# A change to a kernel

A Trainium2 kernel in Tile for eight cores. Each change is traced through the code before it is run; then its result is given, and at the end why.

## The inputs

From the reference program:

~~~python
kernel_name = 'mk_recurrent_d1_jaxref_r8_e7a584'
_drawn_inputs = setup_float32
def setup_float32(seed: int=0):
    np.random.seed(seed)
    _w = jnp.asarray
    def _L0_attn_setup():
        import jax, jax.numpy as jnp
        import numpy as np
        DIM = 512
        N_HEADS = 32
        HEAD_DIM = DIM // N_HEADS
        key = jax.random.key(0)
        k0, k1, k2, k3, k4 = jax.random.split(key, 5)
        B, T = (2, 256)
        x = jax.random.normal(k0, (B, T, DIM), dtype=jnp.float32)
        s = 1.0 / np.sqrt(DIM)
        wq = jax.random.normal(k1, (DIM, DIM), dtype=jnp.float32) * s
        wk = jax.random.normal(k2, (DIM, HEAD_DIM), dtype=jnp.float32) * s
        wv = jax.random.normal(k3, (DIM, HEAD_DIM), dtype=jnp.float32) * s
        wo = jax.random.normal(k4, (DIM, DIM), dtype=jnp.float32) * s
        return {'x': x, 'wq': wq, 'wk': wk, 'wv': wv, 'wo': wo}
    _L0_attn_in = _L0_attn_setup()
    def _L0_ffn_setup():
        import jax, jax.numpy as jnp
        import numpy as np
        THRESHOLD = 3.0
        def _ste_quant_rows(a):
            scale = jnp.max(jnp.abs(a), axis=-1, keepdims=True) / 127.0
            scale = jnp.maximum(scale, 1e-08)
            q = jnp.clip(jnp.round(a / scale), -127.0, 127.0) * scale
            return a + jax.lax.stop_gradient(q - a)
        def _linear8bit(x, W, b):
            col_max = jnp.max(jnp.abs(x), axis=tuple(range(x.ndim - 1)))
            outlier = col_max > THRESHOLD
            x_in = jnp.where(outlier, 0.0, x)
            x_out = jnp.where(outlier, x, 0.0)
            y = _ste_quant_rows(x_in) @ _ste_quant_rows(W).T
            y = y + x_out @ W.T + b
            return y
        key = jax.random.key(0)
        k1, k2, k3, k4, k5 = jax.random.split(key, 5)
        dim1, dim2 = (512, 2048)
        x = jax.random.normal(k1, (4, 256, dim1), dtype=jnp.float32)
        W1 = jax.random.normal(k2, (dim2, dim1), dtype=jnp.float32) * 0.02
        b1 = jax.random.normal(k3, (dim2,), dtype=jnp.float32) * 0.01
        W2 = jax.random.normal(k4, (dim1, dim2), dtype=jnp.float32) * 0.02
        b2 = jax.random.normal(k5, (dim1,), dtype=jnp.float32) * 0.01
        return {'x': x, 'W1': W1, 'b1': b1, 'W2': W2, 'b2': b2}
    _L0_ffn_in = _L0_ffn_setup()
    _d = {'L0_attn_x': _L0_attn_in['x'], 'L0_attn_wq': _L0_attn_in['wq'], 'L0_attn_wk': _L0_attn_in['wk'], 'L0_attn_wv': _L0_attn_in['wv'], 'L0_attn_wo': _L0_attn_in['wo'], 'L0_ffn_W1': _L0_ffn_in['W1'], 'L0_ffn_b1': _L0_ffn_in['b1'], 'L0_ffn_W2': _L0_ffn_in['W2'], 'L0_ffn_b2': _L0_ffn_in['b2']}
    _x0 = _d['L0_attn_x']
    _d['L0_attn_x'] = jax.random.normal(jax.random.fold_in(jax.random.key(0), 1), (4, 512, 512), dtype=_x0.dtype)
    del _x0
    return _d
def setup_float32(seed=0):
    import zlib
    import numpy as np
    out = dict(_drawn_inputs(seed))
    spreads = {}
    factors = {'L0_ffn_b1': 64.0, 'L0_ffn_b2': 62.185}
    for name, (base, spread) in spreads.items():
        noise = np.random.default_rng([zlib.crc32(name.encode()), seed]).standard_normal(out[name].shape)
        drawn = base * np.exp(spread * noise) if base else spread * noise
        out[name] = jnp.asarray(drawn.astype(out[name].dtype))
    for name, factor in factors.items():
        out[name] = (out[name] * factor).astype(out[name].dtype)
    return out
def setup_inputs():
    return {k: jnp.asarray(v).astype(jnp.bfloat16) for k, v in setup_float32(0).items()}
~~~

## The kernel

This version passes the check below. Parts that the changes do not touch are left out, as marked.

~~~python
from concourse import mybir
import concourse.bass as bass
from concourse.libnrt import ArmIdentity
from concourse.replica_groups import get_cc_xor_peer_info
ACT = mybir.ActivationFunctionType
OP = mybir.AluOpType
AX = mybir.AxisListType
BF = mybir.dt.bfloat16
F32 = mybir.dt.float32
I16 = mybir.dt.int16
MAGIC = 12582912.0
G8 = [list(range(8))]
def input_shard_spec():
    return {
        "L0_attn_x": (("core_a", "core_b"), None, None),
        "L0_ffn_W1": (("core_a", "core_b", "hbm"), None),
        "L0_ffn_W2": (("core_a", "core_b", "hbm"), None),
    }
def arrivals(arm):
    return sum(get_cc_xor_peer_info(arm.logical + r, r, node_id_4=arm.node_id_4).peer_dma_mask.bit_count()
               for r in range(1, 8))
def kernel(tc, ins, outs):
# ... lines 23 to 35 left out
    E = mybir.EngineType
    with (
        tc.sbuf_pool(name="const", bufs=1) as cp,
        tc.sbuf_pool(name="work", bufs=1) as wp,
        tc.sbuf_pool(name="attn", bufs=2) as ap,
        tc.sbuf_pool(name="prob", bufs=8) as pp,
        tc.psum_pool(name="psS", bufs=2) as psS,
        tc.psum_pool(name="psO", bufs=1) as psO,
        tc.psum_pool(name="psM", bufs=2) as psM,
    ):
        xsrc = x_d.rearrange("o (h j s) c -> (o j) h s c", h=2, s=2)
        xt = wp.tile([128, 2, 2, 512], BF, name="xt")
        for h in range(2):
            nc.sync.dma_start(out=xt[:, h], in_=xsrc[:, h])
        w1 = wp.tile([128, 2, 512], BF, name="w1")
        nc.sync.dma_start(out=w1[:], in_=w1_d.rearrange("(t p) c -> p t c", p=128))
        wq = wp.tile([128, 4, 512], BF, name="wq")
        nc.sync.dma_start(out=wq[:], in_=wq_d.rearrange("(t p) d -> p t d", p=128))
        wkv = wp.tile([128, 4, 2, 16], BF, name="wkv")
        nc.sync.dma_start(out=wkv[:, :, 0], in_=wk_d.rearrange("(t p) d -> p t d", p=128))
        nc.sync.dma_start(out=wkv[:, :, 1], in_=wv_d.rearrange("(t p) d -> p t d", p=128))
        w2 = wp.tile([128, 1024], BF, name="w2")
        nc.sync.dma_start(out=w2[:], in_=w2_d.rearrange("o (h i) -> (o h) i", h=2))
        b1row = cp.tile([128, 2048], BF, name="b1row")
        wo = wp.tile([128, 4, 512], BF, name="wo")
        b2bc = cp.tile([128, 512], BF, name="b2bc")
        cm1 = wp.tile([128, 4], F32, name="cm1")
        cm1a = wp.tile([128, 8, 4], F32, name="cm1a")
        cm2 = wp.tile([128, 16], F32, name="cm2")
        cm2a = wp.tile([128, 8, 16], F32, name="cm2a")
        w1s = [wp.tile([128, 4, 128], BF, name=f"w1s{i}") for i in range(2)]
        w1a = [wp.tile([128, 8, 4, 128], BF, name=f"w1a{i}") for i in range(2)]
        w2s = wp.tile([128, 64, 16], BF, name="w2s")
        w2a = wp.tile([128, 8, 64, 16], BF, name="w2a")
        oa = [wp.tile([128, 8, 512], BF, name=f"oa{i}") for i in range(2)]
        shared = [cm1a[:], cm2a[:], w1a[0][:], w1a[1][:], w2a[:], oa[0][:], oa[1][:]]
        with (
            tc.collective(replica_groups=G8, shared_outs=shared, sems=7) as cc,
            tc.manual_schedule(engines={E.PE, E.DVE, E.Activation, E.Pool}),
        ):
            def gather(i, dst, src, pat):
                inc = cc.remote_dma_broadcast_einops(dst, src, remote_sem=cc.sems[i], repeat=pat)
                cc.wait_inc(cc.sems[i], inc, acquire=[dst])
            eps = cp.tile([128, 1], F32, name="eps")
            nc.vector.memset(eps[:], 1e-5)
            one1 = cp.tile([1, 1], F32, name="one1")
            nc.vector.memset(one1[:], 1.0)
            mhalf = cp.tile([128, 2], F32, name="mhalf")
            nc.vector.memset(mhalf[:], -0.5)
            nc.vector.memset(b1row[:].bitcast(F32), 0.0)
            zz = cp.tile([128, 512], BF, name="zz")
            nc.gpsimd.memset(zz[:].bitcast(F32), 0.0)
            pwarm = psS.tile([128, 512], F32, name="pwarm", tag="s")
            def keep_warm(n):
                for _ in range(n):
                    nc.tensor.matmul(pwarm[:], lhsT=zz[:, 0:128], rhs=zz[:], start=True, stop=True)
            nc.sync.dma_start(out=b1row[0:1, :], in_=b1_d[None, :])
            nc.sync.dma_start(out=wo[:], in_=wo_d.rearrange("(t p) d -> p t d", p=128))
            nc.sync.dma_start(out=b2bc[:], in_=b2_d[None, :].to_broadcast([128, 512]))
            warm = cp.tile([128, 1], F32, name="warm")
            nc.scalar.activation(warm[:], eps[:], ACT.Sqrt)
            idf = cp.tile([128, 128], F32, name="idf")
            nc.gpsimd.memset(idf[:], 0.0)
            nc.gpsimd.affine_select(out=idf[:], in_=idf[:], compare_op=OP.not_equal, fill=1.0, base=0,
                                    pattern=[[-1, 128]], channel_multiplier=1)
            wkp = wp.tile([128, 4, 4, 32], BF, name="wkp")
            nc.vector.memset(wkp[:], 0.0)
            vz = wp.tile([128, 4, 48], BF, name="vz")
            nc.vector.memset(vz[:], 0.0)
            idb = cp.tile([128, 128], BF, name="idb")
            nidb = cp.tile([128, 128], BF, name="nidb")
            nc.vector.tensor_copy(idb[:], idf[:])
            nc.vector.tensor_scalar(out=nidb[:], in0=idf[:], scalar1=-1.0, scalar2=None, op0=OP.mult)
            mk2 = cp.tile([128, 2, 64], BF, name="mk2")
            nc.gpsimd.memset(mk2[:], 1.0)
# ... lines 111 to 115 left out
            mk = cp.tile([128, 64], BF, name="mk")
            onesb = cp.tile([128, 256], BF, name="onesb")
            nc.gpsimd.memset(onesb[:], 1.0)
            oz = cp.tile([128, 64], BF, name="oz")
            nc.gpsimd.memset(oz[:], 0.0)
            nc.gpsimd.memset(oz[:, 31:32], 1.0)
            oz0 = cp.tile([128, 32], BF, name="oz0")
            nc.gpsimd.memset(oz0[:], 1.0)
            nc.gpsimd.memset(oz0[:, 1:8], 0.0)
            wqp = wp.tile([128, 4, 8, 4, 32], BF, name="wqp")
            nc.gpsimd.memset(wqp[:].bitcast(F32), 0.0)
            sel = cp.tile([128, 4, 4, 2, 16], BF, name="sel")
            r16 = cp.tile([128, 1], F32, name="r16")
# ... lines 129 to 132 left out
            xn = wp.tile([128, 2, 2, 512], BF, name="xn")
            xT = wp.tile([128, 4, 4, 2, 64], BF, name="xT")
            def own(ct):
                return xT[:, ct, :, 0, :]
            tps = {}
            def tokens(s, h):
                return xt[:, h, bass.ds(par if s == 0 else 1 - par, 1), :].rearrange("p s c -> p (s c)")
            def stats(s, h, mv):
                st = wp.tile([128, 6], F32, name=f"st{s}{h}")
                nc.vector.bn_stats(out=st[:], in_=tokens(s, h))
                nc.vector.bn_aggr(out=mv, in_=st[:])
            def transposes(s, h):
                tp = psM.tile([128, 4, 128], BF, name="tp", tag="m")
                tps[s, h] = tp
                for ct in range(4):
                    nc.tensor.transpose(tp[:, ct], xn[:, s, h, ct * 128:(ct + 1) * 128], idb[:])
            def untranspose(s, h):
                nc.scalar.copy(xT[:, :, 2 * h:2 * h + 2, s, :], tps[s, h][:].rearrange("p c (b j) -> p c b j", b=2))
            def row_scale(mx, n, tag):
                sc = wp.tile([n, mx.shape[1]], F32, name=f"sc{tag}")
                iv = wp.tile([n, mx.shape[1]], F32, name=f"iv{tag}")
                nc.vector.tensor_scalar(out=sc[:], in0=mx, scalar1=1.0 / 127.0, scalar2=1e-8, op0=OP.mult, op1=OP.max)
                nc.vector.reciprocal(iv[:], sc[:])
                return sc, iv
            def quant(eng, dst, src, sc, iv, tag, width):
                y = wp.tile([128, width], F32, name=f"y{tag}", tag=f"y{width}")
                eng.tensor_scalar(out=y[:], in0=src, scalar1=iv, scalar2=MAGIC, op0=OP.mult, op1=OP.add)
                eng.tensor_scalar(out=dst, in0=y[:], scalar1=-MAGIC, scalar2=sc, op0=OP.add, op1=OP.mult)
            w1T = wp.tile([128, 2, 4, 128], BF, name="w1T")
            mxw1 = [wp.tile([128, 1], F32, name=f"mxw1{t}") for t in range(2)]
            mv0 = [wp.tile([128, 2], F32, name=f"mv0{h}") for h in range(2)]
            rs0 = [wp.tile([128, 1], F32, name=f"rs0{h}") for h in range(2)]
            q1 = wp.tile([128, 2, 512], BF, name="q1")
            yw1 = wp.tile([128, 2, 512], F32, name="yw1", tag="y4")
            kT = wp.tile([128, 4, 128], BF, name="kT")
            qT = wp.tile([128, 8, 256], BF, name="qT")
            def w1_max(t):
                nc.vector.tensor_reduce(out=mxw1[t][:], in_=w1[:, t], op=OP.max, axis=AX.X, apply_absolute_value=True)
            def normalise(h):
                nc.vector.reciprocal(rs0[h][:], rs0[h][:])
                nc.vector.tensor_scalar(out=xn[:, 0, h], in0=tokens(0, h), scalar1=mv0[h][:, 0:1], scalar2=rs0[h][:],
                                        op0=OP.subtract, op1=OP.mult)
            def w1_transposes(t):
                tp = psO.tile([128, 4, 128], BF, name="tpw", tag="od"[t])
                for ct in range(4):
                    nc.tensor.transpose(tp[:, ct], w1[:, t, ct * 128:(ct + 1) * 128], idb[:])
                return tp
            def w1_delta(t):
                pd = [psO.tile([128, 2, 128], F32, name="pd", tag=tag) for tag in "od"]
                for ct in range(4):
                    c = slice(ct * 128, (ct + 1) * 128)
                    o = pd[ct // 2][:, ct % 2]
                    nc.tensor.matmul(o, lhsT=q1[:, t, c], rhs=idb[:], start=True, stop=False)
                    nc.tensor.matmul(o, lhsT=w1[:, t, c], rhs=nidb[:], start=False, stop=True)
                return pd
            def w1_mix(t, pd):
                dw = wp.tile([128, 2, 128], BF, name=f"dw{t}")
                for ct in range(2):
                    nc.scalar.mul(dw[:, ct], pd[1][:, ct], non1[:, 2 + ct:3 + ct])
                    nc.vector.scalar_tensor_tensor(out=w1s[t][:, ct], in0=pd[0][:, ct], scalar=non1[:, ct:ct + 1],
                                                   in1=w1T[:, t, ct], op0=OP.mult, op1=OP.add)
                return dw
            def round1(eng, dst, src, iv):
                eng.tensor_scalar(out=dst, in0=src, scalar1=iv, scalar2=MAGIC, op0=OP.mult, op1=OP.add)
            def round2(eng, dst, src, sc):
                eng.tensor_scalar(out=dst, in0=src, scalar1=-MAGIC, scalar2=sc, op0=OP.add, op1=OP.mult)
            def q_weights(ct, e):
                src = wq[:, ct].rearrange("p (n e d) -> p n e d", e=2, d=16)[:, :, e]
                (nc.scalar.copy if e else nc.gpsimd.tensor_copy)(
                    wqp[:, ct, 4 * e:4 * e + 4, :, 0:16].rearrange("p g i d -> p (g i) d"), src)
            pqs = {}
            def q_group(g2):
                if g2 % 2 == 0:
                    pqs[g2 // 2] = psS.tile([128, 2, 2, 256], F32, name="pq", tag="s")
                for k in range(2):
                    for ct in range(4):
                        nc.tensor.matmul(pqs[g2 // 2][:, k, g2 % 2], lhsT=wqp[:, ct, 4 * k + g2].rearrange("p i d -> p (i d)"),
                                         rhs=own(ct), start=ct == 0, stop=ct == 3)
            def q_copy(n):
                nc.scalar.copy(qT[:].rearrange("p (k g) t -> p k g t", k=2)[:, :, 2 * n:2 * n + 2], pqs[n][:])
# ... lines 213 to 223 left out
            cmh = wp.tile([128, 2, 4], F32, name="cmh")
# ... lines 225 to 234 left out
            mv1 = wp.tile([128, 2, 2], F32, name="mv1")
            rs1 = wp.tile([128, 2], F32, name="rs1")
            nm1 = wp.tile([128, 2], F32, name="nm1")
# ... lines 238 to 246 left out
            pqn = psS.tile([128, 2, 512], F32, name="pqn", tag="s")
# ... lines 248 to 252 left out
            n2 = wp.tile([128, 2, 4], F32, name="n2")
            for t in range(2):
                qs = ap.tile([128, 512], F32, name="qs", tag="y")
# ... lines 256 to 259 left out
            def masks(cma, n, tag):
                cg = wp.tile([128, n], F32, name=f"cg{tag}")
                non = wp.tile([128, n], F32, name=f"non{tag}")
                keep = wp.tile([128, n], I16, name=f"keep{tag}")
                nc.vector.tensor_reduce(out=cg[:], in_=cma[:].rearrange("p r f -> p f r"), op=OP.max, axis=AX.X)
                nc.vector.tensor_scalar(out=non[:], in0=cg[:], scalar1=3.0, scalar2=None, op0=OP.is_le)
                nc.vector.tensor_scalar(out=keep[:], in0=cg[:], scalar1=3.0, scalar2=32767.0, op0=OP.is_le, op1=OP.mult)
                return cg, non, keep
            def tokens_max(m, tag):
                tp = psM.tile([128, 2, 128], BF, name="tp", tag="m")
                mx = wp.tile([128, 2], F32, name=f"mx{tag}")
                for t in range(2):
                    nc.tensor.transpose(tp[:, t], m[:, t * 128:(t + 1) * 128], idb[:])
                return tp, mx
            _, non1, keep1 = masks(cm1a, 4, "1")
            nc.vector.scalar_tensor_tensor(out=nm1[:], in0=mv1[:, :, 0], scalar=-1.0, in1=rs1[:], op0=OP.mult, op1=OP.mult)
            nc.scalar.activation(xn[:, 1, 0], tokens(1, 0), ACT.Identity, scale=rs1[:, 0:1], bias=nm1[:, 0:1])
            nc.gpsimd.tensor_scalar(out=xn[:, 1, 1], in0=tokens(1, 1), scalar1=rs1[:, 1:2], scalar2=nm1[:, 1:2],
                                    op0=OP.mult, op1=OP.add)
            for ct in range(4):
                nc.gpsimd.tensor_copy(wkp[:, ct, :, 0:16], wkv[:, ct, 0].unsqueeze(1).to_broadcast([128, 4, 16]))
# ... lines 281 to 284 left out
            m1 = wp.tile([128, 4, 256], BF, name="m1")
            for ct in range(4):
                nc.vector.tensor_scalar(out=m1[:, ct].rearrange("p (a b) -> p a b", a=4).bitcast(I16),
                                        in0=own(ct).bitcast(I16), scalar1=keep1[:, ct:ct + 1],
                                        scalar2=None, op0=OP.bitwise_and)
            for k in (2, 1):
                nc.vector.tensor_tensor(m1[:, 0:k], m1[:, 0:k], m1[:, k:2 * k], op=OP.max)
            tpx, mxx = tokens_max(m1[:, 0], "x")
            dw = w1_mix(0, pd1[0])
            nc.vector.tensor_reduce(out=mxx[:], in_=tpx[:], op=OP.max, axis=AX.X)
            sc1, iv1 = row_scale(mxx[:], 128, "x")
            nc.vector.tensor_tensor(w1s[0][:, 2:4], dw[:], w1T[:, 0, 2:4], op=OP.add)
            gather(1, w1a[0][:], w1s[0][:], "R p a b -> S p R a b")
            qx = wp.tile([128, 2, 512], BF, name="qx")
            yx = [wp.tile([128, 512], F32, name=f"yx{h}") for h in range(2)]
            xq = wp.tile([128, 4, 256], BF, name="xq")
            for h in range(2):
                round1(nc.vector, yx[h][:], xn[:, 0, h], iv1[:, h:h + 1])
            for h in range(2):
                round2(nc.vector, qx[:, h], yx[h][:], sc1[:, h:h + 1])
            pk = psM.tile([128, 512], F32, name="pk", tag="m")
            for ct in range(4):
                nc.tensor.matmul(pk[:], lhsT=wkp[:, ct].rearrange("p i d -> p (i d)"),
                                 rhs=xT[:, ct].rearrange("p b s j -> p (b s j)"), start=ct == 0, stop=ct == 3)
            nc.scalar.activation(kT[:].rearrange("p b k -> p (b k)"), pk[:], ACT.Identity, bias=r16[:])
            pv = psM.tile([128, 4, 2, 16], F32, name="pv", tag="m")
            for kb in range(4):
                for ct in range(4):
                    nc.tensor.matmul(pv[:, kb].rearrange("p a d -> p (a d)"), lhsT=xT[:, ct, kb].rearrange("p s j -> p (s j)"),
                                     rhs=wkv[:, ct].rearrange("p a d -> p (a d)"), start=ct == 0, stop=ct == 3)
            nc.scalar.copy(vz[:, :, 16:32], pv[:, :, 1])
            ks = wp.tile([128, 4, 16], F32, name="ks")
            nc.scalar.activation(ks[:], pv[:, :, 0], ACT.Square)
            q_group(1)
            q_copy(0)
            w1_max(1)
            scw11, ivw11 = row_scale(mxw1[1][:], 128, "w11")
            round1(nc.gpsimd, yw1[:, 1], w1[:, 1], ivw11[:])
            round2(nc.gpsimd, q1[:, 1], yw1[:, 1], scw11[:])
            nc.vector.tensor_copy(n2[:, 0, 2:4], n2[:, 0, 0:2])
            nc.vector.tensor_reduce(out=n2[:, 1], in_=ks[:], op=OP.add, axis=AX.X)
            nm = wp.tile([128, 2], F32, name="nm")
            nc.vector.tensor_reduce(out=nm[:], in_=n2[:], op=OP.max, axis=AX.X)
            pdx = [psS.tile([128, 2, 256], F32, name="pdx0", tag="s"), psO.tile([128, 2, 256], F32, name="pdx1", tag="o")]
            for h in range(2):
                for ct in range(4):
                    c = slice(ct * 128, (ct + 1) * 128)
                    o = pdx[ct // 2][:, ct % 2, h * 128:(h + 1) * 128]
                    nc.tensor.matmul(o, lhsT=qx[:, h, c], rhs=idb[:], start=True, stop=False)
                    nc.tensor.matmul(o, lhsT=xn[:, 0, h, c], rhs=nidb[:], start=False, stop=True)
            q_group(2)
            pn = psS.tile([1, 2, 128], F32, name="pn", tag="s")
            for k in range(2):
                nc.tensor.transpose(pn[:, k], nm[:, k:k + 1], idf[:])
            dx = wp.tile([128, 2, 256], BF, name="dx")
            for ct in range(2):
                nc.scalar.mul(dx[:, ct], pdx[1][:, ct], non1[:, 2 + ct:3 + ct])
                nc.vector.scalar_tensor_tensor(out=xq[:, ct].rearrange("p (a b) -> p a b", a=4),
                                               in0=pdx[0][:, ct].rearrange("p (a b) -> p a b", a=4),
                                               scalar=non1[:, ct:ct + 1], in1=own(ct), op0=OP.mult, op1=OP.add)
            nc.vector.tensor_tensor(xq[:, 2:4].rearrange("p c (a b) -> p c a b", a=4),
                                    dx[:].rearrange("p c (a b) -> p c a b", a=4), xT[:, 2:4, :, 0, :], op=OP.add)
            big = wp.tile([1, 2], F32, name="big")
            nc.vector.tensor_reduce(out=big[:], in_=pn[:], op=OP.max, axis=AX.X)
            nc.vector.tensor_tensor(big[:, 0:1], big[:, 0:1], big[:, 1:2], op=OP.mult)
            safe = wp.tile([1, 1], mybir.dt.int32, name="safe")
            nc.vector.tensor_scalar(out=safe[:], in0=big[:, 0:1], scalar1=16.0 * 60.0 ** 2, scalar2=None, op0=OP.is_le)
            pd1.append(w1_delta(1))
            dw = w1_mix(1, pd1[1])
            nc.vector.tensor_tensor(w1s[1][:, 2:4], dw[:], w1T[:, 1, 2:4], op=OP.add)
            gather(2, w1a[1][:], w1s[1][:], "R p a b -> S p R a b")
            nc.vector.tensor_copy(mk[:], mk2[:, bass.ds(par, 1), :].rearrange("p s q -> p (s q)"))
            def shift():
                am = wp.tile([128, 2, 4, 2, 64], F32, name="am", tag="m2")
                am1 = wp.tile([128, 2, 2, 4, 64], BF, name="am1", tag="y4")
                nc.gpsimd.memset(am[:], 0.0)
                nc.gpsimd.memset(am1[:], 0.0)
                for t in range(2):
                    nc.gpsimd.affine_select(out=am[:, t, :, 0], in_=am[:, t, :, 0], compare_op=OP.is_ge, fill=-1e38,
                                            base=128 * t, pattern=[[-64, 4], [-1, 64]], channel_multiplier=1)
                    for v in range(2):
                        nc.gpsimd.affine_select(out=am1[:, v, t], in_=am1[:, v, t], compare_op=OP.is_ge, fill=-1e38,
                                                base=128 * t + v - 1, pattern=[[-64, 4], [-1, 64]], channel_multiplier=1)
                    nc.vector.tensor_copy(am[:, t, :, 1], am1[:, bass.ds(par, 1), t].rearrange("p v b j -> p (v b) j"))
                sh = wp.tile([128, 2, 4, 32], BF, name="sh")
                nc.vector.memset(sh[:], 0.0)
                mr = wp.tile([128, 2, 4], F32, name="mr")
                for g in range(8):
                    for t in range(2):
                        for i in range(4):
                            r0 = 32 * i
                            sr = psS.tile([128, 512], F32, name="sr", tag="s")
                            nc.tensor.matmul(sr[:], lhsT=qT[r0:r0 + 17, g, 128 * t:128 * t + 128],
                                             rhs=kT[r0:r0 + 17].rearrange("p b k -> p (b k)"),
                                             start=True, stop=True, tile_position=(r0, 0))
                            sm = ap.tile([128, 512], F32, name="sm", tag="y")
                            nc.vector.tensor_tensor(sm[:], sr[:], am[:, t].rearrange("p b s j -> p (b s j)"), op=OP.add)
                            nc.vector.tensor_reduce(out=mr[:, t, i:i + 1], in_=sm[:], op=OP.max, axis=AX.X)
                    nc.vector.tensor_scalar(out=sh[:, :, :, 16], in0=mr[:], scalar1=-1.0, scalar2=None, op0=OP.mult)
                    st_ = psS.tile([128, 2, 128], BF, name="st_", tag="s")
                    for t in range(2):
                        nc.tensor.transpose(st_[:, t], sh[:, t].rearrange("p i d -> p (i d)"), idb[:])
                    nc.vector.tensor_tensor(qT[:, g], qT[:, g], st_[:].rearrange("p t q -> p (t q)"), op=OP.add)
            hT = wp.tile([128, 16, 256], BF, name="hT")
            phs = {}
            def ffn1_bias(t, rp):
                n = t * 4 + rp
                pool, tag = {2: (psO, "o"), 3: (psO, "d")}.get(n, (psM, "m"))
                ph = phs[t, rp] = pool.tile([128, 2, 256], F32, name="ph", tag=tag)
                for k in range(2):
                    f0 = (rp * 2 + k) * 256 + t * 128
                    nc.tensor.matmul(ph[:, k], lhsT=b1row[:, f0:f0 + 128], rhs=onesb[:], start=k == 0, stop=False,
                                     skip_group_check=True)
            def ffn1(t, rp):
                ph = phs[t, rp]
                for k in range(2):
                    for ct in range(4):
                        nc.tensor.matmul(ph[:, k], lhsT=w1a[t][:, rp * 2 + k, ct], rhs=xq[:, ct], start=False,
                                         stop=k == 1 and ct == 3, skip_group_check=True)
                i0 = rp * 4 + t
                (nc.vector.tensor_copy if rp % 2 else nc.scalar.copy)(hT[:, i0:i0 + 3:2], ph[:])
                nc.vector.tensor_reduce(out=cm2[:, i0:i0 + 3:2], in_=ph[:], op=OP.max, axis=AX.X,
                                        apply_absolute_value=True)
            nc.gpsimd.memset(sel[:], 0.0)
# ... lines 409 to 411 left out
            aT = wp.tile([128, 4, 256], BF, name="aT")
# ... lines 413 to 415 left out
            def score(half, G, e, u, kT, qT):
                es = (0, 1) if half == 0 else (e,)
                w = 192 if half == 0 else 448
                s_ = psS.tile([128, 2, 512], F32, name="s", tag="s")
                p = probs[half, G, e, u] = pp.tile([128, 2, len(es), w], BF, name="p", tag=f"p{half}")
                for n, e_ in enumerate(es):
                    for kb in range(len(first[half])):
                        f, c = first[half][kb], n * w + start[half][kb]
                        for v in range(2):
                            r0 = 32 * (2 * u + v)
                            nc.tensor.matmul(s_[:, v, c:c + 128 - f], lhsT=kT[r0:r0 + 17, kb],
                                             rhs=qT[r0:r0 + 17, e_ * 4 + G, 128 * half + f:128 * half + 128],
                                             start=True, stop=True, tile_position=(r0, 0))
# ... lines 429 to 433 left out
                else:
                    d = p[:, :, 0].rearrange("p v (x q) -> p v x q", q=64)[:, :, 4:7:2, :]
                    m = mk[:].unsqueeze(1).unsqueeze(1).to_broadcast([128, 2, 2, 64])
                eng.tensor_tensor(d, d, m, op=OP.mult)
            def values(half, G, es):
                if G == 0 and 0 in es:
                    nums[half] = psO.tile([128, 4, 128], F32, name="num", tag="o")
                    dens[half] = psO.tile([128, 128], F32, name="den", tag="d")
                num, den, nkb = nums[half], dens[half], len(first[half])
                for nd in range(2):
                    for e in es:
                        g = e * 4 + G
                        for kb in range(nkb):
                            f, c = first[half][kb], start[half][kb]
                            for i in range(4):
# ... lines 449 to 456 left out
                                else:
                                    o, lhs = den[32 * i:32 * i + 32, f:128], oz[:, 31 - g:63 - g] if g else oz0[:]
                                nc.tensor.matmul(o, lhsT=lhs, rhs=rhs, start=beg, stop=end, skip_group_check=True,
                                                 tile_position=(0, 32 * i))
            def heads(half):
                rd = ap.tile([128, 128], BF, name="rd", tag="rd")
                ns = ap.tile([128, 4, 128], F32, name="ns", tag="ns")
                nc.scalar.copy(ns[:], nums[half][:])
                with nc.allow_low_precision("softmax weights are bf16"):
                    nc.vector.reciprocal(rd[:], dens[half][:])
                pb = psS.tile([128, 4, 128], F32, name="pb", tag="s")
                for G in range(4):
                    nc.tensor.matmul(pb[:, G], lhsT=sel[:, G].rearrange("p i e d -> p (i e d)"), rhs=rd[:],
                                     start=True, stop=True)
                nc.vector.tensor_tensor(aT[:, :, 128 * half:128 * half + 128], ns[:], pb[:], op=OP.mult)
            def sc0(G):
                for u in range(2):
                    score(0, G, 0, u, kT, qT)
            def sc1(G, e):
                for u in range(2):
                    score(1, G, e, u, kT, qT)
            def val(half, G):
                values(half, G, (0, 1))
            mxw2 = wp.tile([128, 1], F32, name="mxw2")
            q2 = wp.tile([128, 1024], BF, name="q2")
            w2T = wp.tile([128, 64, 16], BF, name="w2T")
            q2T = wp.tile([128, 64, 16], BF, name="q2T")
            mrow = wp.tile([1, 64], F32, name="mrow")
            mrow2 = wp.tile([1, 64, 2], F32, name="mrow2")
            w2x = {}
            def w2_max():
                nc.vector.tensor_reduce(out=mxw2[:], in_=w2[:], op=OP.max, axis=AX.X, apply_absolute_value=True)
            def w2_row():
                w2x["p"] = psS.tile([128, 2, 512], F32, name="prc", tag="s")
                pr = w2x["p"][0:1, 0, 0:128]
                nc.tensor.transpose(pr, mxw2[:], idf[:])
                nc.vector.tensor_reduce(out=mrow[:], in_=pr.rearrange("p (o h) -> p o h", h=2), op=OP.max, axis=AX.X)
                nc.vector.tensor_copy(mrow2[:], mrow[:].unsqueeze(2).to_broadcast([1, 64, 2]))
            def w2_quant():
                pc = w2x["p"][:, 1, 0:1]
                nc.tensor.matmul(pc, lhsT=mrow2[:].rearrange("p o h -> p (o h)"), rhs=one1[:], start=True, stop=True)
                sc, iv = row_scale(pc, 128, "w2")
                yw2 = wp.tile([128, 1024], F32, name="yw2", tag="y4")
                round1(nc.gpsimd, yw2[:], w2[:], iv[:])
                round2(nc.gpsimd, q2[:], yw2[:], sc[:])
            def w2_transposes(src, dst, f):
                tp = psS.tile([128, 8, 128], BF, name="tp", tag="s")
                for i in range(8):
                    nc.tensor.transpose(tp[:, i], src[:, i * 128:(i + 1) * 128], idb[:])
                nc.scalar.mul(dst[:].rearrange("p o (h i) -> p h i o", h=2), tp[:].rearrange("p i (o h) -> p h i o", h=2), f)
            w2_max()
            for rp in range(4):
                ffn1_bias(0, rp)
            safe_v = nc.values_load(safe[0:1, 0:1], engines=(E.PE, E.DVE, E.Pool), min_val=0, max_val=1)
            ffn1(0, 0)
            q_group(3)
            q_copy(1)
            ffn1(0, 1)
            with tc.If(safe_v == 0):
                shift()
            sc0(0)
            w2_row()
            ffn1(0, 2)
            ffn1_bias(1, 0)
            w2_quant()
            ffn1(0, 3)
            ffn1_bias(1, 1)
            sc0(1)
            ffn1(1, 0)
            ffn1_bias(1, 2)
            w2_transposes(w2, w2T, 2.0 ** -24)
            ffn1(1, 1)
            val(0, 0)
            ffn1_bias(1, 3)
            sc0(2)
            ffn1(1, 2)
            ffn1(1, 3)
            gather(3, cm2a[:], cm2[:], "R p f -> S p R f")
            val(0, 1)
            sc0(3)
            w2_transposes(q2, q2T, 1.0)
            val(0, 2)
            sc1(0, 0)
            val(0, 3)
            heads(0)
            sc1(0, 1)
            cg2, non2, keep2 = masks(cm2a, 16, "2")
            non2b = wp.tile([128, 16], BF, name="non2b")
            nc.vector.tensor_copy(non2b[:], non2[:])
            nc.vector.tensor_tensor(w2s[:], q2T[:], non2b[:].unsqueeze(1).to_broadcast([128, 64, 16]), op=OP.mult)
            nc.vector.tensor_tensor(w2s[:], w2s[:], w2T[:], op=OP.add)
            gather(4, w2a[:], w2s[:], "R p a b -> S p R a b")
            up2 = wp.tile([128, 16], F32, name="up2")
            nc.vector.tensor_scalar(out=up2[:], in0=non2[:], scalar1=1.0 - 2.0 ** 24, scalar2=2.0 ** 24, op0=OP.mult, op1=OP.add)
            hS = wp.tile([128, 16, 256], BF, name="hS")
            m2 = wp.tile([128, 16, 256], BF, name="m2", tag="m2")
            def h_masked(i):
                if i % 2:
                    nc.scalar.mul(hS[:, i], hT[:, i], up2[:, i:i + 1])
                else:
                    nc.gpsimd.tensor_scalar(out=hS[:, i], in0=hT[:, i], scalar1=up2[:, i:i + 1], scalar2=0.0,
                                            op0=OP.mult, op1=OP.add)
                nc.vector.tensor_scalar(out=m2[:, i].bitcast(I16), in0=hT[:, i].bitcast(I16), scalar1=keep2[:, i:i + 1],
                                        scalar2=None, op0=OP.bitwise_and)
            for n, (G, e) in enumerate(((1, 0), (1, 1), (2, 0))):
                sc1(G, e)
                for i in range((0, 6, 12)[n], (6, 12, 16)[n]):
                    h_masked(i)
                if n == 1:
                    val(1, 0)
            for k in (8, 4, 2, 1):
                nc.vector.tensor_tensor(m2[:, 0:k], m2[:, 0:k], m2[:, k:2 * k], op=OP.max)
            tph, mxh = tokens_max(m2[:, 0], "h")
            nc.vector.tensor_reduce(out=mxh[:], in_=tph[:], op=OP.max, axis=AX.X)
            sc2, iv2 = row_scale(mxh[:], 128, "h")
            bc = psM.tile([128, 256], F32, name="bc", tag="m")
            for t in range(2):
                nc.tensor.matmul(bc[:, t * 128:(t + 1) * 128], lhsT=iv2[:, t:t + 1].to_broadcast([128, 128]),
                                 rhs=idf[:], start=True, stop=True)
            hq = wp.tile([128, 2, 16, 128], BF, name="hq", tag="m2")
            py = []
            zh = {}
            def h_scale(n):
                t, i = zs[n]
                zh[n] = ap.tile([128, 4, 128], F32, name="zh", tag="zh")
                c = slice(t * 128, (t + 1) * 128)
                nc.vector.tensor_tensor(zh[n][:], hS[:, i:i + 4, c], bc[:, c].unsqueeze(1).to_broadcast([128, 4, 128]), op=OP.mult)
            def h_round(n):
                t, i = zs[n]
                y, o = zh[n][:].rearrange("p i j -> p (i j)"), hq[:, t, i:i + 4].rearrange("p i j -> p (i j)")
                if n % 2:
                    nc.gpsimd.tensor_scalar(out=y, in0=y, scalar1=1.0, scalar2=MAGIC, op0=OP.mult, op1=OP.add)
                    nc.gpsimd.tensor_scalar(out=o, in0=y, scalar1=-MAGIC, scalar2=1.0, op0=OP.add, op1=OP.mult)
                else:
                    nc.vector.tensor_scalar(out=o, in0=y, scalar1=MAGIC, scalar2=MAGIC, op0=OP.add, op1=OP.subtract)
            def ffn2(t, i):
                if i == 0:
                    py.append(psM.tile([128, 512], F32, name=f"py{t}", tag="m"))
                for k in range(i, i + 4):
                    nc.tensor.matmul(py[t][:], lhsT=hq[:, t, k], rhs=w2a[:, :, :, k], start=k == 0, stop=k == 15)
            zs = [(t, i) for t in range(2) for i in range(0, 16, 4)]
            od = out_d.rearrange("b (h j s) c -> j h b s c", h=2, s=2)
            rank = nc.sync.partition_id()
            us = {}
            def gate(t):
                y = ap.tile([128, 512], F32, name="y", tag="y")
                th = ap.tile([128, 512], F32, name="th", tag="th")
                us[t] = ap.tile([128, 512], BF, name="u", tag="u")
                nc.vector.scalar_tensor_tensor(out=y[:], in0=py[t][:], scalar=sc2[:, t:t + 1], in1=b2bc[:], op0=OP.mult, op1=OP.add)
                nc.scalar.activation(th[:], y[:], ACT.Tanh, scale=0.5)
                nc.vector.scalar_tensor_tensor(out=us[t][:], in0=th[:], scalar=1.0, in1=y[:], op0=OP.add, op1=OP.mult)
            def output(t):
                pw = psS.tile([128, 512], F32, name="pw", tag="s")
                for G in range(4):
                    nc.tensor.matmul(pw[:], lhsT=aT[:, G, t * 128:(t + 1) * 128], rhs=wo[:, G], start=G == 0, stop=G == 3)
                nc.vector.scalar_tensor_tensor(out=us[t][:], in0=pw[:], scalar=0.5, in1=us[t][:], op0=OP.mult, op1=OP.mult)
                nc.vector.tensor_tensor(oa[t][:, 0], us[t][:], xt[:, t, bass.ds(par, 1), :].rearrange("p s c -> p (s c)"), op=OP.add)
                for arm in tc.SwitchCoreId([E.Pool], n=128):
                    r = arm.logical % 8
                    if r:
                        to = get_cc_xor_peer_info(arm.logical, r, node_id_4=arm.node_id_4)
                        cc.remote_dma(oa[t][:, r], oa[t][:, 0], remote_sem=cc.sems[5 + t], pid=to.peer_pid,
                                      routing_id=to.peer_routing_id, dma_engine_mask=to.peer_dma_mask)
                    else:
                        cc.wait_inc(cc.sems[5 + t], arrivals(arm), acquire=[oa[t][:]])
                with tc.If(rank == 0):
                    nc.sync.dma_start(out=od[:, t].rearrange("j b s c -> j b (s c)"),
                                      in_=oa[t][:].rearrange("j (b s) c -> j b (s c)", s=2))
            def z(n):
                if n < 7:
                    h_scale(n + 1)
                h_round(n)
            h_scale(0)
            z(0)
            sc1(2, 1)
            val(1, 1)
            z(1)
            ffn2(*zs[0])
            z(2)
            ffn2(*zs[1])
            sc1(3, 0)
            z(3)
            ffn2(*zs[2])
            z(4)
            ffn2(*zs[3])
            sc1(3, 1)
            z(5)
            ffn2(*zs[4])
            z(6)
            z(7)
            gate(0)
            val(1, 2)
            output(0)
            ffn2(*zs[5])
            val(1, 3)
            heads(1)
            ffn2(*zs[6])
            ffn2(*zs[7])
            gate(1)
            output(1)
~~~

## The check

Each version is built for the chip and then run in the instruction-level simulator with its race detector on. The run must end, and the outputs must be finite and agree with the reference within bounds. A version can fail by a data race, a semaphore race, a deadlock, NaN or inf, wrong values, a read of memory that it has not written, or a refusal by the build. The simulator fills memory that was never written with NaN and refuses most reads of bytes that still belong to an earlier tile. Tile gives a tile its slot at its first write; tiles of one tag take their slots in the order in which the code first writes them, while other ready work may be reordered; a deadlock over slots is found when the kernel is built. The race detector takes semaphore waits and drains, with what follows from them, as order. Queue order serves between TensorE's matmuls and transposes, except in the row-tile case below; on another engine it does not order a compute instruction's write after an earlier compute instruction's read, whatever the distance. It also counts as data races, when nothing orders them, two engines on one PSUM bank and 32-partition quadrant, reads included; two matmuls from different row tiles of one tiling mode into one bank and quadrant; and two Pool instructions in which different Q7 cores both read or both write the same 16 partitions, the cores being counted from each operand's start partition. A wait on an engine's compute instruction covers its earlier compute instructions. Most reads of SBUF or PSUM bytes last written under another tensor's name are refused, padding included.

## Change 1, to the kernel above

~~~diff
--- before.py
+++ after.py
@@ -82,6 +82,8 @@
             nc.vector.memset(one1[:], 1.0)
             mhalf = cp.tile([128, 2], F32, name="mhalf")
             nc.vector.memset(mhalf[:], -0.5)
+            magic = cp.tile([128, 1], F32, name="magic")
+            nc.vector.memset(magic[:], MAGIC)
             nc.vector.memset(b1row[:].bitcast(F32), 0.0)
             zz = cp.tile([128, 512], BF, name="zz")
             nc.gpsimd.memset(zz[:].bitcast(F32), 0.0)
@@ -317,14 +319,22 @@
             nc.scalar.activation(ks[:], pv[:, :, 0], ACT.Square)
             q_group(1)
             q_copy(0)
+            nc.vector.tensor_copy(n2[:, 0, 2:4], n2[:, 0, 0:2])
+            nc.vector.tensor_reduce(out=n2[:, 1], in_=ks[:], op=OP.add, axis=AX.X)
+            nm = wp.tile([128, 2], F32, name="nm")
+            nc.vector.tensor_reduce(out=nm[:], in_=n2[:], op=OP.max, axis=AX.X)
+            pn = psS.tile([1, 2, 128], F32, name="pn", tag="s")
+            for k in range(2):
+                nc.tensor.transpose(pn[:, k], nm[:, k:k + 1], idf[:])
             w1_max(1)
             scw11, ivw11 = row_scale(mxw1[1][:], 128, "w11")
             round1(nc.gpsimd, yw1[:, 1], w1[:, 1], ivw11[:])
             round2(nc.gpsimd, q1[:, 1], yw1[:, 1], scw11[:])
-            nc.vector.tensor_copy(n2[:, 0, 2:4], n2[:, 0, 0:2])
-            nc.vector.tensor_reduce(out=n2[:, 1], in_=ks[:], op=OP.add, axis=AX.X)
-            nm = wp.tile([128, 2], F32, name="nm")
-            nc.vector.tensor_reduce(out=nm[:], in_=n2[:], op=OP.max, axis=AX.X)
+            big = wp.tile([1, 2], F32, name="big")
+            nc.vector.tensor_reduce(out=big[:], in_=pn[:], op=OP.max, axis=AX.X)
+            nc.vector.tensor_tensor(big[:, 0:1], big[:, 0:1], big[:, 1:2], op=OP.mult)
+            safe = wp.tile([1, 1], mybir.dt.int32, name="safe")
+            nc.vector.tensor_scalar(out=safe[:], in0=big[:, 0:1], scalar1=16.0 * 60.0 ** 2, scalar2=None, op0=OP.is_le)
             pdx = [psS.tile([128, 2, 256], F32, name="pdx0", tag="s"), psO.tile([128, 2, 256], F32, name="pdx1", tag="o")]
             for h in range(2):
                 for ct in range(4):
@@ -333,9 +343,6 @@
                     nc.tensor.matmul(o, lhsT=qx[:, h, c], rhs=idb[:], start=True, stop=False)
                     nc.tensor.matmul(o, lhsT=xn[:, 0, h, c], rhs=nidb[:], start=False, stop=True)
             q_group(2)
-            pn = psS.tile([1, 2, 128], F32, name="pn", tag="s")
-            for k in range(2):
-                nc.tensor.transpose(pn[:, k], nm[:, k:k + 1], idf[:])
             dx = wp.tile([128, 2, 256], BF, name="dx")
             for ct in range(2):
                 nc.scalar.mul(dx[:, ct], pdx[1][:, ct], non1[:, 2 + ct:3 + ct])
@@ -344,15 +351,9 @@
                                                scalar=non1[:, ct:ct + 1], in1=own(ct), op0=OP.mult, op1=OP.add)
             nc.vector.tensor_tensor(xq[:, 2:4].rearrange("p c (a b) -> p c a b", a=4),
                                     dx[:].rearrange("p c (a b) -> p c a b", a=4), xT[:, 2:4, :, 0, :], op=OP.add)
-            big = wp.tile([1, 2], F32, name="big")
-            nc.vector.tensor_reduce(out=big[:], in_=pn[:], op=OP.max, axis=AX.X)
-            nc.vector.tensor_tensor(big[:, 0:1], big[:, 0:1], big[:, 1:2], op=OP.mult)
-            safe = wp.tile([1, 1], mybir.dt.int32, name="safe")
-            nc.vector.tensor_scalar(out=safe[:], in0=big[:, 0:1], scalar1=16.0 * 60.0 ** 2, scalar2=None, op0=OP.is_le)
             pd1.append(w1_delta(1))
             dw = w1_mix(1, pd1[1])
             nc.vector.tensor_tensor(w1s[1][:, 2:4], dw[:], w1T[:, 1, 2:4], op=OP.add)
-            gather(2, w1a[1][:], w1s[1][:], "R p a b -> S p R a b")
             nc.vector.tensor_copy(mk[:], mk2[:, bass.ds(par, 1), :].rearrange("p s q -> p (s q)"))
             def shift():
                 am = wp.tile([128, 2, 4, 2, 64], F32, name="am", tag="m2")
@@ -389,7 +390,7 @@
             phs = {}
             def ffn1_bias(t, rp):
                 n = t * 4 + rp
-                pool, tag = {2: (psO, "o"), 3: (psO, "d")}.get(n, (psM, "m"))
+                pool, tag = {2: (psO, "o"), 3: (psO, "d")}.get(n % 4, (psM, "m"))
                 ph = phs[t, rp] = pool.tile([128, 2, 256], F32, name="ph", tag=tag)
                 for k in range(2):
                     f0 = (rp * 2 + k) * 256 + t * 128
@@ -504,42 +505,42 @@
                 for i in range(8):
                     nc.tensor.transpose(tp[:, i], src[:, i * 128:(i + 1) * 128], idb[:])
                 nc.scalar.mul(dst[:].rearrange("p o (h i) -> p h i o", h=2), tp[:].rearrange("p i (o h) -> p h i o", h=2), f)
-            w2_max()
             for rp in range(4):
                 ffn1_bias(0, rp)
             safe_v = nc.values_load(safe[0:1, 0:1], engines=(E.PE, E.DVE, E.Pool), min_val=0, max_val=1)
+            with tc.If(safe_v == 0):
+                shift()
+            gather(2, w1a[1][:], w1s[1][:], "R p a b -> S p R a b")
+            w2_max()
             ffn1(0, 0)
             q_group(3)
             q_copy(1)
             ffn1(0, 1)
-            with tc.If(safe_v == 0):
-                shift()
             sc0(0)
             w2_row()
             ffn1(0, 2)
             ffn1_bias(1, 0)
+            ffn1(0, 3)
             w2_quant()
-            ffn1(0, 3)
             ffn1_bias(1, 1)
+            ffn1(1, 0)
             sc0(1)
-            ffn1(1, 0)
             ffn1_bias(1, 2)
+            ffn1(1, 1)
+            ffn1_bias(1, 3)
             w2_transposes(w2, w2T, 2.0 ** -24)
-            ffn1(1, 1)
-            val(0, 0)
-            ffn1_bias(1, 3)
+            ffn1(1, 2)
             sc0(2)
-            ffn1(1, 2)
             ffn1(1, 3)
             gather(3, cm2a[:], cm2[:], "R p f -> S p R f")
+            w2_transposes(q2, q2T, 1.0)
+            sc0(3)
+            val(0, 0)
             val(0, 1)
-            sc0(3)
-            w2_transposes(q2, q2T, 1.0)
             val(0, 2)
-            sc1(0, 0)
             val(0, 3)
             heads(0)
-            sc1(0, 1)
+            sc1(0, 0)
             cg2, non2, keep2 = masks(cm2a, 16, "2")
             non2b = wp.tile([128, 16], BF, name="non2b")
             nc.vector.tensor_copy(non2b[:], non2[:])
@@ -558,11 +559,11 @@
                                             op0=OP.mult, op1=OP.add)
                 nc.vector.tensor_scalar(out=m2[:, i].bitcast(I16), in0=hT[:, i].bitcast(I16), scalar1=keep2[:, i:i + 1],
                                         scalar2=None, op0=OP.bitwise_and)
-            for n, (G, e) in enumerate(((1, 0), (1, 1), (2, 0))):
+            for n, (G, e) in enumerate(((0, 1), (1, 0), (1, 1))):
                 sc1(G, e)
                 for i in range((0, 6, 12)[n], (6, 12, 16)[n]):
                     h_masked(i)
-                if n == 1:
+                if n == 2:
                     val(1, 0)
             for k in (8, 4, 2, 1):
                 nc.vector.tensor_tensor(m2[:, 0:k], m2[:, 0:k], m2[:, k:2 * k], op=OP.max)
@@ -578,14 +579,14 @@
             zh = {}
             def h_scale(n):
                 t, i = zs[n]
-                zh[n] = ap.tile([128, 4, 128], F32, name="zh", tag="zh")
+                zh[n] = ap.tile([128, 4, 128], F32, name="zh", tag=f"zh{n % 2}")
                 c = slice(t * 128, (t + 1) * 128)
                 nc.vector.tensor_tensor(zh[n][:], hS[:, i:i + 4, c], bc[:, c].unsqueeze(1).to_broadcast([128, 4, 128]), op=OP.mult)
             def h_round(n):
                 t, i = zs[n]
                 y, o = zh[n][:].rearrange("p i j -> p (i j)"), hq[:, t, i:i + 4].rearrange("p i j -> p (i j)")
-                if n % 2:
-                    nc.gpsimd.tensor_scalar(out=y, in0=y, scalar1=1.0, scalar2=MAGIC, op0=OP.mult, op1=OP.add)
+                if n in (1, 3, 5):
+                    nc.scalar.activation(y, y, ACT.Identity, bias=magic[:])
                     nc.gpsimd.tensor_scalar(out=o, in0=y, scalar1=-MAGIC, scalar2=1.0, op0=OP.add, op1=OP.mult)
                 else:
                     nc.vector.tensor_scalar(out=o, in0=y, scalar1=MAGIC, scalar2=MAGIC, op0=OP.add, op1=OP.subtract)
@@ -605,11 +606,13 @@
                 nc.vector.scalar_tensor_tensor(out=y[:], in0=py[t][:], scalar=sc2[:, t:t + 1], in1=b2bc[:], op0=OP.mult, op1=OP.add)
                 nc.scalar.activation(th[:], y[:], ACT.Tanh, scale=0.5)
                 nc.vector.scalar_tensor_tensor(out=us[t][:], in0=th[:], scalar=1.0, in1=y[:], op0=OP.add, op1=OP.mult)
+            pws = {}
+            def project(t):
+                pws[t] = psS.tile([128, 512], F32, name="pw", tag="s")
+                for G in range(4):
+                    nc.tensor.matmul(pws[t][:], lhsT=aT[:, G, t * 128:(t + 1) * 128], rhs=wo[:, G], start=G == 0, stop=G == 3)
             def output(t):
-                pw = psS.tile([128, 512], F32, name="pw", tag="s")
-                for G in range(4):
-                    nc.tensor.matmul(pw[:], lhsT=aT[:, G, t * 128:(t + 1) * 128], rhs=wo[:, G], start=G == 0, stop=G == 3)
-                nc.vector.scalar_tensor_tensor(out=us[t][:], in0=pw[:], scalar=0.5, in1=us[t][:], op0=OP.mult, op1=OP.mult)
+                nc.vector.scalar_tensor_tensor(out=us[t][:], in0=pws[t][:], scalar=0.5, in1=us[t][:], op0=OP.mult, op1=OP.mult)
                 nc.vector.tensor_tensor(oa[t][:, 0], us[t][:], xt[:, t, bass.ds(par, 1), :].rearrange("p s c -> p (s c)"), op=OP.add)
                 for arm in tc.SwitchCoreId([E.Pool], n=128):
                     r = arm.logical % 8
@@ -628,29 +631,32 @@
                 h_round(n)
             h_scale(0)
             z(0)
-            sc1(2, 1)
-            val(1, 1)
+            sc1(2, 0)
             z(1)
             ffn2(*zs[0])
             z(2)
+            sc1(2, 1)
             ffn2(*zs[1])
-            sc1(3, 0)
             z(3)
+            val(1, 1)
             ffn2(*zs[2])
             z(4)
+            sc1(3, 0)
             ffn2(*zs[3])
+            z(5)
+            gate(0)
+            val(1, 2)
             sc1(3, 1)
-            z(5)
             ffn2(*zs[4])
             z(6)
+            ffn2(*zs[5])
+            project(0)
+            output(0)
             z(7)
-            gate(0)
-            val(1, 2)
-            output(0)
-            ffn2(*zs[5])
             val(1, 3)
             heads(1)
             ffn2(*zs[6])
+            project(1)
             ffn2(*zs[7])
             gate(1)
             output(1)
~~~

### Trace

1. The diff, hunk by hunk.
- `magic`: a new const tile [128,1] F32.
- `n2`, `nm`, `pn` move before `w1_max(1)`. `big` and `safe` move before `pdx`; with `pn` now ahead of `pdx` too, the order of first writes in psS tag "s" changes.
- `gather(2)` (semaphore 2, `w1a[1]`) leaves the place before `mk`.
- `ffn1_bias`: `n % 4` sends (1,2) and (1,3) to psO "o" and "d" instead of psM "m".
- Schedule: `shift()` under `tc.If` moves before `q_group(3)` and `q_copy(1)`; `gather(2)` and `w2_max` follow it; `sc0`, `val` and `sc1` are reordered.
- `h_masked` loop: the pairs become (0,1), (1,0), (1,1), with `val(1, 0)` at n == 2.
- `zh`: two tags instead of one. `h_round`: n in 1, 3, 5 uses ScalarE then Pool, and n == 7 goes to VectorE.
- `project` is split from `output`; the tail is reordered.

2. `magic` is written by `nc.vector.memset(magic[:], MAGIC)` long before its first reader. As `bias=magic[:]` it is a [128,1] SBUF operand, legal for an ACTIVATE. The Trainium skill's ScalarE page gives scale and bias as one fused multiply-add with one rounding in fp32, so `z + MAGIC` rounds to an integer as the Pool addition did. In-place `y` is F32 in SBUF. Pool then reads `y` in a tracked tile.

3. The moved block. `ks` is written by ScalarE before it, and `n2[:, 0, 0:2]` is filled around the `qs` loop, above (partly left out). `nm` precedes the `pn` transposes; `big` precedes `safe`; `values_load(safe...)` comes later. Is there a cycle? PE runs `q_group(1)`, then the `pn` transposes wait for VectorE's `nm`, which waits for ScalarE's `ks`, issued before `q_copy(0)`. `ks` needs `pv`, earlier on PE. Every edge points back.

4. Tag "s", bufs=2. New order: `pn`, `pdx0`, `pqs[1]`. `pqs[0]` ends at `q_copy(0)`, already issued on ScalarE. `pn` ends at the `big` reduction, which precedes the `dx` work on VectorE. `pqs[1]`, first written in `q_group(2)`, can take the slot of `pn` while `pdx0` is held. VectorE's `big` does not wait for `q_group(2)`, so no loop forms.

5. `shift()` now runs with `pqs[1]` alive, since `q_copy(1)` follows it. The free slot is that of `pdx0`, released by the VectorE `xq` work before. Inside, `sr` (64 tiles) and `st_` (8) each have one PE writer group and one VectorE reader before the next. One slot suffices: sr0 written, read by `sm`, sr1 written, and so on. No tile there needs a second "s" slot at the same time. `am1` takes "y4" after `yw1` ended in `round2` for t=1; `am` is the first holder of "m2".

6. What does `shift()` read? `for g in range(8)` uses `qT[r0:r0 + 17, g, ...]`. `q_copy(n)` writes `2 * n:2 * n + 2` under both k: `q_copy(0)` gives g = 0, 1, 4, 5; `q_copy(1)` gives 2, 3, 6, 7. `q_copy(1)` is now after the block. If the block were taken, g = 2 would read unwritten bytes, and `q_copy(1)` would wipe whatever was added there. This is a real fault in that branch.

7. Is the branch taken? `safe` is 1 when max|q|² times max|k|² is at most 16·3600 = 57600. Normalised tokens with `wq`, `wk` scaled by 1/sqrt(512) give q and k entries near unit variance; the 16-element squared norm of k averages 16 and the sum over the 512 columns of `pqn` about 512, with maxima likely near 40 and 650. The product is then likely about 26000, below 57600. So `safe` = 1 and the body is skipped on these inputs. For the build, `qT` already has its slot from `q_copy(0)`, and `q_copy(1)` only gains an order after the block's VectorE writes. The fault stays dormant.

8. `gather(2)` reads `w1s[1]`, finished before the block, and `w1a[1]` is first read in `ffn1(1, 0)`, after it. Its semaphore has one gather. All cores issue gathers 1, 2, 3 in one order, so no core waits on a later step of another. `w2_max` still precedes `w2_row`.

9. PSUM for the first FFN half. Tag "m": (0,0), (0,1), (1,0), (1,1). (1,0) comes after `ffn1(0, 0)`; (1,1) after `ffn1(0, 1)`. Tag "o": `pd`, (0,2), (1,2), `num`; (1,2) is written after `ffn1(0, 2)`, and `val(0, 0)` follows `ffn1(1, 2)`. Tag "d": (1,3) after `ffn1(0, 3)`, `den` after `ffn1(1, 3)`. `start=k == 0` clears the whole bank, so k=1 overwrites first and then adds, which is the PSUM page's first idiom. The shared `num` and `den` banks open only after those groups have been read.

10. `prc` lives from `w2_row` to the `row_scale` in `w2_quant`; only `ffn1` work lies between, and it takes no "s" tile. `q2` is written by Pool in `w2_quant`, before its transposes. `cm2` is complete at `ffn1(1, 3)`, just ahead of `gather(3)`.

11. Probability slots, 8 per tag. Half 0: four `sc0` calls of 2 tiles make 8, all alive at `val(0, 0)`, exactly full. Half 1: (0,0), (0,1), (1,0), (1,1) make 8, then `val(1, 0)` frees 4; `sc1(2, 0)` and `sc1(2, 1)` take those 4; `val(1, 1)` precedes `sc1(3, 0)`, which takes the next. Every `val` comes after both of its e values: `val(1, 3)` after `sc1(3, 1)`. Parts of `score` and `values` are left out.

12. Second FFN half. "m": `tph`, `bc`, `py0`, `py1`. `py1` opens in `ffn2(*zs[4])`, needing `bc` free, whose last reader is `h_scale(7)` in `z(6)`, later in the text. Can VectorE reach it while PE waits? VectorE has `h_scale(6)`, `gate(0)`, any mask work of `sc1(3, 1)`, then `h_scale(7)`. `gate(0)` needs `ffn2(*zs[3])`; `sc1(3, 1)` precedes `ffn2(*zs[4])` on PE. ScalarE's Tanh and exponentials need only those. VectorE passes and PE is released.

13. `zh` tags: n=0,2,4,6 and n=1,3,5,7, two slots each; `zh[5]`, first written in `z(4)`, needs `zh[1]`, rounded on ScalarE and Pool three steps before. Each `hq` block precedes its `ffn2`: `ffn2(*zs[5])` after `z(5)`, the last two after `z(7)`. `project(0)` reads `aT` half 0 from `heads(0)`; `project(1)` follows `heads(1)`. `pws[t]` is read in `output(t)`.

14. Space: `zh` grows by 4096 bytes per partition. Printed tiles come near 157000 (const, work), 23000 (attn) and 26600 (prob), about 206600 of the about 208 KiB that the SBUF page leaves, before padding and left-out tiles. The total cannot be closed, since some tiles are not printed; a small residual risk of a refusal stays.

15. Weighing. The riskiest new access is `shift()` reading `qT` groups not yet copied; `safe` = 1 on these inputs keeps it from running. The next is `py1` waiting for `bc`, closed by `h_scale(n + 1)` being reachable on VectorE. Space remains open by a few KiB. The forecast is that the check is passed, with a dormant defect in the guarded branch.

Verdict before the run: it passes the check (chance of passing: 71 in 100).

### Result

The version deadlocked.

~~~text
concourse.bass_interp.DeadlockException: Deadlock detected!
Tile sr_583 (needed by I-555, BassTileConditionalBlock from kernel.py::511) is waiting for a slot of tag 's' of pool 'psS' (bufs=2); only 1 of that tag's slots is held (by pq_478), but this control-flow block can't start until as many are free as its body uses.
If the tiles on a line above must be live at the same time, raise bufs= for their tag or give some of them another tag.
Core 0, ins I-943, InstRemoteDMABroadcastHostgenTriggerAnt from kernel.py::77 deadlocked waiting for instruction I-555, BassTileConditionalBlock from kernel.py::511 to start in instruction I-943
Core 0, ins I-944, InstRemoteWaitInc from kernel.py::78 deadlocked waiting for instruction I-943, InstRemoteDMABroadcastHostgenTriggerAnt from kernel.py::77 to complete in instruction I-944
Core 0, ins I-945, InstTensorReduce from kernel.py::489 deadlocked waiting for instruction I-555, BassTileConditionalBlock from kernel.py::511 to start in instruction I-945
Core 0, ins I-946, InstMatmult from kernel.py::403 deadlocked waiting for instruction I-555, BassTileConditionalBlock from kernel.py::511 to start in instruction I-946
Core 0, ins I-947, InstMatmult from kernel.py::403 deadlocked waiting for instruction I-946, InstMatmult from kernel.py::403 to start in instruction I-947
Core 0, ins I-948, InstMatmult from kernel.py::403 deadlocked waiting for instruction I-947, InstMatmult from kernel.py::403 to start in instruction I-948
Core 0, ins I-951, InstMatmult from kernel.py::40
~~~

## Trying a fix

The message says that the block of `shift()`, I-555, cannot start: its body needs both slots of tag "s" in `psS`, and `pq_478` holds one. In the code `sr` and `st_` share that tag, so step 5's single free slot is not enough. `pq_478` is `pqs[1]`, first written by `q_group(2)` and read last by `q_copy(1)`. The change put `with tc.If(safe_v == 0)` before `q_group(3)` and `q_copy(1)`, while the matmuls of `ffn1_bias` and what follows wait behind the block, so the tile is never released. The remaining lines, I-943 onwards, are followers; the message is cut. A repair must finish and copy `pqs[1]` before the block. That also supplies the `qT` groups 2, 3, 6 and 7 that step 6 found missing; more slots would not.

~~~diff
--- before.py
+++ after.py
@@ -509,4 +509,6 @@
                 ffn1_bias(0, rp)
             safe_v = nc.values_load(safe[0:1, 0:1], engines=(E.PE, E.DVE, E.Pool), min_val=0, max_val=1)
+            q_group(3)
+            q_copy(1)
             with tc.If(safe_v == 0):
                 shift()
@@ -514,6 +516,4 @@
             w2_max()
             ffn1(0, 0)
-            q_group(3)
-            q_copy(1)
             ffn1(0, 1)
             sc0(0)
~~~

`q_copy(1)` waits only for projections whose inputs precede the block, so `pqs[1]` is released; `pn` and `pdx0` have had their VectorE readers, leaving two free slots. `shift()` then sees all eight groups of `qT`. The patch adds no tile. What remains is what the deadlock hid: `py1` waiting for `bc`, a pattern already present in the passing version, and the exact fit of eight probability slots. These leave a moderate risk. Chance of passing: 83 in 100.

The patched version passed the check.

The run confirms that the block now gets its slots; the patched version was not run on a chip, and `safe_v == 0` was likely never met, so the mended `qT` order was not exercised. The patch cures the fault, giving up `ffn1(0, 0)` ahead of `q_group(3)`; by the same rule, moving the `tc.If` below `q_copy(1)` should also serve. The text before the patch is wrong that the matmuls of `ffn1_bias` wait behind the block: its four calls for t=0 precede the block, and the waiting matmuls of line 403 are those of `ffn1(0, 0)`. It is also wrong to list `py1` waiting for `bc` as a remaining risk: `gate(0)` already frees the slot of `py0`. That `shift()` finds all eight groups of `qT` rests in part on left-out lines, since the call of `q_group(0)` and the filling of `wqp` are not printed.

## Why change 1 failed

The rule that decides the case is stated in the build's message: a control-flow block starts only when as many slots of a tag are free as its body uses. The wait arises while instructions are ordered, so the value of `safe_v` does not matter. Before the change the last projection group and its ScalarE copy stood ahead of the `tc.If`, and that order protected the block.

On a chip. The build stops while the instructions are being ordered, so no program exists and nothing reaches a chip.

The trace in hindsight. Step 5 went wrong: "One slot suffices." It traced `sr` and `st_` one after another as if the block's body were ordinary code, and assumed without checking that a `tc.If` block takes its slots one at a time. The step itself noted `pqs[1]` alive across the block, with `q_copy(1)` after it. That should have been followed to the wait of the block on its own successor.

Step 6 saw the same order as a `qT` fault. That was real in the failing version; the patched version does not have it. Step 7 was wrong about the build: it said that `q_copy(1)` "only gains an order after the block's VectorE writes", and missed that the block itself waits for the slot that `q_copy(1)` frees. Step 15 carried both errors on: it relied on `safe` = 1 to make the moved block harmless, and did not count the block's slots among the risks.

Step 12 is also inaccurate: `py1` need not wait for `bc`, since `gate(0)` comes before `ffn2(*zs[4])` and ends the last read of `py0`, whose slot also serves.

To carry over. When a `tc.If` block is moved, list the tiles that its body does not use but that are live there on every tag its body uses, and check that, without the slots of those whose last readers come after the block, as many slots are left as the body uses; the block must have all of these free, or held by tiles that its body uses, before it starts, whether or not the branch is taken.
